# Start of the expert phase on the GpSimd queue: where block 0's gather takes its row list, and how the first three gathers are paced

A Trainium2 kernel in raw Bass, reviewed for correctness before it was run.

## The reference

~~~python
import numpy as np
import jax
import jax.numpy as jnp
def _softmax(x, axis=-1):
    return jax.nn.softmax(x, axis=axis)
def _gelu(x):
    return jax.nn.gelu(x, approximate=True)
def _silu(x):
    return jax.nn.silu(x)
def _sigmoid(x):
    return jax.nn.sigmoid(x)
def _layernorm(x, axis=-1, eps=1e-05):
    m = jnp.mean(x, axis=axis, keepdims=True)
    v = jnp.var(x, axis=axis, keepdims=True)
    return (x - m) / jnp.sqrt(v + eps)
def _scatter_add(tgt, idx, src, axis=0):
    return tgt.at[idx].add(src)
def _segment_sum(src, seg, n):
    return jax.ops.segment_sum(src, seg, n)
kernel_name = 'mk_adaln_ffn_d1_seqx_r4_cf9f3c'
def setup_inputs(seed: int=0):
    np.random.seed(seed)
    _w = jnp.asarray
    def _rec_inputs():
        import jax
        import jax.numpy as jnp
        _rk = jax.random.key(seed)
        x = -0.000125 + 0.9999 * jax.random.normal(jax.random.fold_in(_rk, 1), (128, 64, 256), jnp.float32)
        _lenS = 64 - jax.random.randint(jax.random.fold_in(_rk, 7), (128,), 0, max(1, 64 // 4) + 1, jnp.int32)
        _lenS2 = 64 - jax.random.randint(jax.random.fold_in(_rk, 8), (128,), 0, max(1, 64 // 4) + 1, jnp.int32)
        cond_1024 = 0.00513981 + 1.0024 * jax.random.normal(jax.random.fold_in(_rk, 11), (128, 256), jnp.float32)
        return (x, cond_1024)
    x, cond_1024 = _rec_inputs()
    def _L0_cond_setup():
        import jax, jax.numpy as jnp
        import numpy as np
        IN_FEATURES = 256
        OUT_FEATURES = 256
        BATCH = 32
        SEQ = 256
        EPS = 1e-08
        key = jax.random.key(seed)
        k1, k2, k3 = jax.random.split(key, 3)
        Efou = jax.random.normal(k1, (BATCH, SEQ, IN_FEATURES), dtype=jnp.float32)
        y = jax.random.normal(k2, (BATCH, IN_FEATURES), dtype=jnp.float32)
        weight = jax.random.normal(k3, (IN_FEATURES, OUT_FEATURES), dtype=jnp.float32)
        return {'Efou': Efou, 'y': y, 'weight': weight}
    _L0_cond_all = _L0_cond_setup()
    _L0_cond_in = {k: v for k, v in _L0_cond_all.items() if k in ('weight',)}
    del _L0_cond_all
    def _L0_ffn_setup():
        import jax, jax.numpy as jnp
        import numpy as np
        TOP_K = 2
        CAP_FACTOR = 1.25
        def _gelu(x):
            return 0.5 * x * (1.0 + jnp.tanh(jnp.sqrt(2.0 / jnp.pi) * (x + 0.044715 * x ** 3)))
        key = jax.random.key(seed)
        ks = jax.random.split(key, 6)
        B, S, D, F, E = (4, 512, 256, 1024, 8)
        return {'hidden_states': jax.random.normal(ks[0], (B, S, D), dtype=jnp.float32), 'wr': jax.random.normal(ks[1], (E, D), dtype=jnp.float32) * 0.02, 'w1': jax.random.normal(ks[2], (E, D, F), dtype=jnp.float32) * 0.02, 'b1': jnp.zeros((E, F), dtype=jnp.float32), 'w2': jax.random.normal(ks[3], (E, F, D), dtype=jnp.float32) * 0.02, 'b2': jnp.zeros((E, D), dtype=jnp.float32)}
    _L0_ffn_all = _L0_ffn_setup()
    _L0_ffn_in = {k: v for k, v in _L0_ffn_all.items() if k in ('wr', 'w1', 'b1', 'w2', 'b2')}
    del _L0_ffn_all
    return {'x': x, 'cond_1024': cond_1024, 'L0_cond_weight': _L0_cond_in['weight'], 'L0_ffn_wr': _L0_ffn_in['wr'], 'L0_ffn_w1': _L0_ffn_in['w1'], 'L0_ffn_b1': _L0_ffn_in['b1'], 'L0_ffn_w2': _L0_ffn_in['w2'], 'L0_ffn_b2': _L0_ffn_in['b2']}
def reference(x, cond_1024, L0_cond_weight, L0_ffn_wr, L0_ffn_w1, L0_ffn_b1, L0_ffn_w2, L0_ffn_b2):
    import jax
    import jax.numpy as jnp
    def _L0_cond_ref(Efou, y, weight):
        import jax, jax.numpy as jnp
        import numpy as np
        IN_FEATURES = 256
        OUT_FEATURES = 256
        BATCH = 32
        SEQ = 256
        EPS = 1e-08
        scale = 1.0 / np.sqrt(np.float32(weight.shape[0]))
        ys = y * scale
        d = jax.lax.rsqrt(jnp.einsum('bi,io->bo', ys * ys, weight * weight) + EPS)
        out = jnp.einsum('bsi,io->bso', Efou * ys[:, None, :], weight) * d[:, None, :]
        return out
    def _L0_ffn_ref(hidden_states, wr, w1, b1, w2, b2):
        import jax, jax.numpy as jnp
        import numpy as np
        TOP_K = 2
        CAP_FACTOR = 1.25
        def _gelu(x):
            return 0.5 * x * (1.0 + jnp.tanh(jnp.sqrt(2.0 / jnp.pi) * (x + 0.044715 * x ** 3)))
        B, S, D = hidden_states.shape
        E = wr.shape[0]
        x = hidden_states.reshape(-1, D)
        T = x.shape[0]
        logits = x @ wr.T
        vals, idx = jax.lax.top_k(logits, TOP_K)
        sparse = jnp.full((T, E), -jnp.inf, dtype=logits.dtype)
        sparse = sparse.at[jnp.arange(T)[:, None], idx].set(vals)
        gating = jax.nn.softmax(sparse, axis=-1)
        cap = max(8, int(max(1, T * TOP_K // E) * CAP_FACTOR))
        mask = (idx[:, :, None] == jnp.arange(E)).any(axis=1)
        pos = jnp.cumsum(mask.astype(jnp.int32), axis=0) - 1
        keep = mask & (pos < cap)
        slot = jnp.where(keep, pos, cap)
        e_grid = jnp.broadcast_to(jnp.arange(E)[None, :], (T, E))
        t_grid = jnp.broadcast_to(jnp.arange(T)[:, None], (T, E))
        dispatch = jnp.full((E, cap + 1), T, dtype=jnp.int32)
        dispatch = dispatch.at[e_grid, slot].set(t_grid)[:, :cap]
        x_pad = jnp.concatenate([x, jnp.zeros((1, D), x.dtype)], axis=0)
        g_pad = jnp.concatenate([gating, jnp.zeros((1, E), gating.dtype)], axis=0)
        xg = x_pad[dispatch]
        h = _gelu(jnp.einsum('ecd,edf->ecf', xg, w1) + b1[:, None, :])
        y = jnp.einsum('ecf,efd->ecd', h, w2) + b2[:, None, :]
        g = g_pad[dispatch, jnp.arange(E)[:, None]]
        wy = y * g[..., None]
        out = jax.ops.segment_sum(wy.reshape(-1, D), dispatch.reshape(-1), num_segments=T + 1)[:T]
        return out.reshape(B, S, D)
    x = x + _L0_ffn_ref(_L0_cond_ref(x, cond_1024, L0_cond_weight), L0_ffn_wr, L0_ffn_w1, L0_ffn_b1, L0_ffn_w2, L0_ffn_b2)
    return x
_drawn_inputs = setup_inputs
def setup_inputs(seed=0):
    import zlib
    import numpy as np
    out = dict(_drawn_inputs(seed))
    spreads = {'L0_ffn_b1': (0.0, 0.305), 'L0_ffn_b2': (0.0, 0.1)}
    factors = {}
    for name, (base, spread) in spreads.items():
        noise = np.random.default_rng([zlib.crc32(name.encode()), seed]).standard_normal(out[name].shape)
        drawn = base * np.exp(spread * noise) if base else spread * noise
        out[name] = jnp.asarray(drawn.astype(out[name].dtype))
    for name, factor in factors.items():
        out[name] = (out[name] * factor).astype(out[name].dtype)
    return out
~~~

## The kernel before

This version passed the check below.

~~~python
from contextlib import ExitStack
import numpy as np
import concourse.bass as bass
from concourse import mybir
F32 = mybir.dt.float32
F32R = mybir.dt.float32r
BF16 = mybir.dt.bfloat16
I32 = mybir.dt.int32
ALU = mybir.AluOpType
ACT = mybir.ActivationFunctionType
AX_X = mybir.AxisListType.X
P = 128
B, S, D = 128, 64, 256
E, F, TOP_K = 8, 1024, 2
T = B * S
CAP = max(8, int(max(1, T * TOP_K // E) * 1.25))
KC = D // P
FC = F // P
EPS = 1e-8
TILES = 4
ROWS = TILES * P
GROUPS = T // ROWS
GB = ROWS // S
SUBS = 2
SLOTS = SUBS * P
BLOCKS = CAP // SLOTS
LEAST = 3
TILES_E = CAP // P
COLS = E * TILES_E + SUBS
TABLE = P * COLS
RING = 4
OPEN = 2
assert CAP % SLOTS == 0 and ROWS == 512 and T % (4 * ROWS) == 0
WCOLS = KC * F
PIECE = 512
PIECES = 2 * WCOLS // PIECE
PAD = SUBS * P
NO_SLOT = float(1 << 22)
BIG = 3.0e38
def build(nc, x, cond, w, wr_t, w1, b1_t, w2, b2, ident, tri, expert_low, slot_base, token_ids,
          plan_consts, empty_table, out):
    hidden = nc.dram_tensor("hidden", [T + PAD, D], F32, kind="Internal").ap()
    table = nc.dram_tensor("table", [TABLE, 2], I32, kind="Internal").ap()
    x_rows = x.rearrange("b s d -> (b s) d").rearrange("(g j p) d -> g p j d", j=TILES, p=P)
    out_rows = out[0:T, :].rearrange("(g j p) d -> g p j d", j=TILES, p=P)
    hidden_rows = hidden[0:T, :].rearrange("(g j p) d -> g p j d", j=TILES, p=P)
    table_rows = table.rearrange("(p c) v -> p c v", p=P)
    w1_rows = w1.rearrange("e (k p) f -> e p k f", p=P)
    w2_rows = w2.rearrange("e (c p) d -> e p c d", p=P)
    with ExitStack() as ctx:
        def sb(name, shape, dt=F32):
            return ctx.enter_context(nc.sbuf_tensor("sb_" + name, shape, dt))
        def sem(name):
            return ctx.enter_context(nc.semaphore(name))
        bank = [ctx.enter_context(nc.psum_tensor(f"bank{i}", [P, 512], F32)) for i in range(8)]
        ident_sb = sb("ident", [P, P])
        tri_f = sb("tri_f", [P, P])
        tri_sb = sb("tri", [P, P], BF16)
        ones_sb = sb("ones", [P, P], BF16)
        low_sb = sb("expert_low", [P, E])
        base_sb = sb("slot_base", [P, E])
        ids_sb = sb("ids", [P, T // P], I32)
        cond_sb = sb("cond", [P, D])
        w_sb = sb("w", [P, KC, D])
        wsq_sb = sb("wsq", [P, KC, D])
        wr_sb = sb("wr", [P, KC, E])
        b1_sb = sb("b1", [P, E * FC])
        b2_sb = sb("b2", [P, E * D])
        warm_sb = sb("warm", [P, 1])
        b1_now = [sb(f"b1_now{u}", [P, FC]) for u in range(2)]
        zero_sb = sb("zero", [P, D])
        plan_sb = sb("plan_consts", [P, BLOCKS + (E + 1) * E])
        steps_e = sb("steps_e", [P, E, BLOCKS])
        count_e = sb("count_e", [P, E + 1])
        sums_e = sb("sums_e", [P, E + 1, E])
        before_e = sb("before_e", [P, E + 1])
        plan_f = sb("plan_f", [P, E + 1])
        plan = sb("plan", [P, 2 * (E + 1)], I32)
        ys_t = sb("ys_t", [P, KC, B])
        ysq_t = sb("ysq_t", [P, KC, B])
        var_t = sb("var_t", [P, KC * B])
        root_t = sb("root_t", [P, KC * B])
        tmp_t = sb("tmp_t", [P, KC * B])
        d_t = sb("d_t", [P, KC, B])
        x_sb = [sb(f"x{u}", [P, TILES, D]) for u in range(2)]
        xs_t = sb("xs_t", [P, KC, ROWS])
        hid_t = sb("hid_t", [P, KC, ROWS])
        hid_sb = [sb(f"hid{u}", [P, TILES, D]) for u in range(2)]
        RE = [P, TILES, E]
        logits = sb("logits", RE)
        rest = sb("rest", RE)
        hit = sb("hit", RE)
        first = sb("first", RE)
        second = sb("second", RE)
        mask = sb("mask", RE, BF16)
        before = sb("before", [P, TILES + 1, E], BF16)
        slot_e = sb("slot_e", RE)
        over = sb("over", RE)
        top = sb("top", [P, 2, TILES])
        low = sb("low", [P, 2, TILES])
        gap = sb("gap", [P, TILES])
        ratio = sb("ratio", [P, TILES])
        total = sb("total", [P, TILES])
        picked = sb("picked", [P, 2, TILES, E])
        slot_of = sb("slot_of", [P, 2, TILES], I32)
        low_bits = sb("low_bits", [P, 2, TILES], I32)
        high_bits = sb("high_bits", [P, 2, TILES], I32)
        slots = [sb(f"slots{u}", [P, 2, TILES], I32) for u in range(2)]
        pay = [sb(f"pay{u}", [P, 2, TILES, 2], I32) for u in range(2)]
        w_raw = sb("w_raw", [P, 2 * WCOLS])
        w_hi = [sb(f"w_hi{u}", [P, 2 * WCOLS], F32R) for u in range(2)]
        w_lo = [sb(f"w_lo{u}", [P, 2 * WCOLS], F32R) for u in range(2)]
        table_sb = sb("table", [P, COLS, 2], I32)
        gather_ids = sb("gather_ids", [P, SUBS], I32)
        add_ids = sb("add_ids", [P, SUBS], I32)
        ids_ring = sb("ids_ring", [P, 4 * SUBS], I32)
        xg_first = sb("xg_first", [P, SUBS, D])
        xg = sb("xg", [P, SUBS, D])
        XT = KC * SLOTS
        xt_hi = sb("xt_hi", [P, XT], F32R)
        xt_lo = sb("xt_lo", [P, XT], F32R)
        h_raw = [sb(f"h_raw{i}", [P, SLOTS]) for i in range(RING)]
        h_hi = [sb(f"h_hi{i}", [P, SLOTS], F32R) for i in range(RING)]
        h_lo = [sb(f"h_lo{i}", [P, SLOTS], F32R) for i in range(RING)]
        y_sb = [sb(f"y{s}", [P, D]) for s in range(SUBS)]
        first_in = sem("first_in")
        const_in = sem("const_in")
        late_in = sem("late_in")
        table_empty = sem("table_empty")
        pad_zero = sem("pad_zero")
        set_dve = sem("set_dve")
        set_pe = sem("set_pe")
        set_act = sem("set_act")
        w_loaded = sem("w_loaded")
        x_loaded = [sem(f"x_loaded{u}") for u in range(2)]
        hid_stored = [sem(f"hid_stored{u}") for u in range(2)]
        scattered = [sem(f"scattered{u}") for u in range(2)]
        out_written = sem("out_written")
        added = sem("added")
        y_free = sem("y_free")
        t_done = sem("t_done")
        xs_ready = sem("xs_ready")
        m_done = sem("m_done")
        hid_ready = sem("hid_ready")
        l_done = sem("l_done")
        back_done = sem("back_done")
        hid_copied = sem("hid_copied")
        step = sem("step")
        chain = sem("chain")
        mask_ready = sem("mask_ready")
        pos_done = sem("pos_done")
        gap_ready = sem("gap_ready")
        ratio_ready = sem("ratio_ready")
        pay_ready = sem("pay_ready")
        pool_paced = sem("pool_paced")
        sp_paced = sem("sp_paced")
        bias_now = sem("bias_now")
        totals_done = sem("totals_done")
        plan_step = sem("plan_step")
        plan_ready = sem("plan_ready")
        table_loaded = sem("table_loaded")
        gather_listed = sem("gather_listed")
        add_listed = sem("add_listed")
        gathered = sem("gathered")
        w_hi_done = sem("w_hi_done")
        w_lo_done = sem("w_lo_done")
        xt_hi_done = sem("xt_hi_done")
        xt_ready = sem("xt_ready")
        xt_used = sem("xt_used")
        h_open = sem("h_open")
        gelu_done = sem("gelu_done")
        h_ready = sem("h_ready")
        y_done = sem("y_done")
        y_biased = sem("y_biased")
        y_ready = sem("y_ready")
        CONSTS = 5
        SPLIT_AT = (2, 3, 4, 5)
        assert PIECES == 2 * len(SPLIT_AT) and LEAST > 2 and BLOCKS < 16
        y_bank = [bank[2], bank[3]]
        h_bank = bank[4:8]
        out_filled = 16 * (SUBS + GROUPS)
        PEEL = 4
        def plan_of(eng, e):
            both = eng.value_load(plan[0:1, bass.ds(e, 1)], min_val=0)
            before = both // 16
            return before, before + both % 16 + LEAST
        def all_blocks(eng, less=0):
            at = less * (E + 1) + E
            return eng.value_load(plan[0:1, at:at + 1], min_val=16 * (E - less) * LEAST) // 16
        block = ctx.enter_context(nc.Block())
        @block.sync
        def _(sp):
            sp.dma_start(cond_sb[:, :], cond).then_inc(first_in, 16)
            sp.dma_start(ident_sb[:, :], ident).then_inc(first_in, 16)
            sp.dma_start(w_sb[:, :, :], w.rearrange("(k p) o -> p k o", p=P)).then_inc(first_in, 16)
            sp.dma_start(x_sb[1][:, :, :], x_rows[1, :, :, :]).then_inc(x_loaded[1], 16)
            sp.dma_start(table, empty_table).then_inc(table_empty, 16)
            sp.wait_ge(set_dve, 1)
            for s in range(SUBS):
                rows = slice(T + s * P, T + (s + 1) * P)
                sp.dma_start(hidden[rows, :], zero_sb[:, :]).then_inc(pad_zero, 16)
                sp.dma_start(out[rows, :], zero_sb[:, :]).then_inc(out_written, 16)
            def load_weights(e):
                sp.dma_start(w_raw[:, 0:WCOLS].rearrange("p (k f) -> p k f", k=KC),
                             w1_rows[e, :, :, :]).then_inc(w_loaded, 16)
                sp.dma_start(w_raw[:, WCOLS:2 * WCOLS].rearrange("p (c d) -> p c d", c=FC),
                             w2_rows[e, :, :, :]).then_inc(w_loaded, 16)
            load_weights(0)
            def stage1(g, u, t, refill=True):
                sp.wait_ge(x_loaded[u], 16 * (t + 1))
                sp.dma_start(out_rows[g, :, :, :], x_sb[u][:, :, :]).then_inc(out_written, 16)
                if refill:
                    sp.wait_ge(out_written, 16 * (g + 1 + SUBS))
                    sp.sem_inc(sp_paced)
                    sp.wait_ge(t_done, g + 1)
                    sp.dma_start(x_sb[u][:, :, :], x_rows[g + 2, :, :, :]).then_inc(x_loaded[u], 16)
            with sp.Fori(0, GROUPS // 2 - 1) as t:
                for u in range(2):
                    stage1(t * 2 + u, u, t)
            for g in range(GROUPS - 2, GROUPS):
                stage1(g, g % 2, g // 2, refill=False)
            for u in range(2):
                sp.wait_ge(scattered[u], 16 * 2 * TILES * (GROUPS // 2))
            sp.dma_start(table_sb[:, :, :], table_rows).then_inc(table_loaded, 16)
            with sp.Fori(0, E) as e:
                sp.wait_ge(w_lo_done, PIECES * (e + 1))
                load_weights((e + 1) % E)
            sp.wait_ge(plan_ready, 1)
            n_all = all_blocks(sp)
            sp.wait_ge(added, n_all * (16 * SUBS))
            sp.sem_inc(sp_paced)
            sp.wait_ge(w_loaded, 32 * (E + 1))
            sp.wait_ge(gathered, n_all * (16 * SUBS) + 16 * SUBS)
            sp.sem_inc(sp_paced)
        @block.gpsimd
        def _(pool):
            pool.wait_ge(table_empty, 16)
            def scatter(g, u, t):
                pool.wait_ge(pay_ready, g + 1)
                pool.sem_inc(pool_paced)
                for j in range(TILES):
                    for c in range(TOP_K):
                        pool.indirect_dma_start(
                            table, bass.IndirectOffsetOnAxis(slots[u][:, c, j:j + 1], axis=0),
                            pay[u][:, c, j, :], None, bounds_check=TABLE - 1, oob_is_err=False,
                        ).then_inc(scattered[u], 16)
            with pool.Fori(0, GROUPS // 2) as t:
                for u in range(2):
                    scatter(t * 2 + u, u, t)
            def gather(into=xg):
                for s in range(SUBS):
                    pool.indirect_dma_start(
                        into[:, s, :], None, hidden,
                        bass.IndirectOffsetOnAxis(gather_ids[:, s:s + 1], axis=0),
                    ).then_inc(gathered, 16)
            def list_block(k, tile):
                ids = table_sb[:, bass.ds(tile, SUBS), 0]
                pool.tensor_copy(gather_ids[:, :], ids)
                pool.tensor_copy(ids_ring[:, bass.ds((k % 4) * SUBS, SUBS)], ids).then_inc(gather_listed, 1)
            def add_tile(b, s):
                pool.indirect_dma_start(
                    out, bass.IndirectOffsetOnAxis(add_ids[:, s:s + 1], axis=0),
                    y_sb[s][:, :], None, compute_op=ALU.add,
                ).then_inc(added, 16)
            def adds_landed(b):
                pool.wait_ge(added, b * (16 * SUBS) + 16 * SUBS)
                pool.sem_inc(y_free, SUBS)
            def begin_adds(b):
                pool.wait_ge(y_ready, b * SUBS + 1)
                pool.sem_inc(pool_paced)
                pool.tensor_copy(add_ids[:, :], ids_ring[:, bass.ds((b % 4) * SUBS, SUBS)]).then_inc(add_listed, 1)
                pool.wait_ge(add_listed, b + 1)
                pool.sem_inc(pool_paced)
                add_tile(b, 0)
            def end_adds(b):
                pool.wait_ge(y_ready, b * SUBS + 2)
                pool.sem_inc(pool_paced)
                add_tile(b, 1)
                adds_landed(b)
            def one_block(b, tile):
                k = b + 3
                begin_adds(b)
                pool.wait_ge(t_done, GROUPS + k)
                pool.sem_inc(pool_paced)
                list_block(k, tile)
                pool.wait_ge(gather_listed, k + 1)
                pool.sem_inc(pool_paced)
                gather()
                end_adds(b)
            pool.wait_ge(pad_zero, 16 * SUBS)
            for u in range(2):
                pool.wait_ge(hid_stored[u], 16 * (GROUPS // 2))
            pool.sem_inc(y_free, SUBS)
            pool.wait_ge(table_loaded, 16)
            for k in range(3):
                if k == 1:
                    pool.wait_ge(gathered, 16 * SUBS)
                if k == 2:
                    pool.wait_ge(t_done, GROUPS + k)
                list_block(k, k * SUBS)
                pool.wait_ge(gather_listed, k + 1)
                gather(xg if k else xg_first)
            pool.wait_ge(out_written, out_filled)
            pool.wait_ge(plan_ready, 1)
            _, end = plan_of(pool, 0)
            with pool.Fori(0, end - 3) as b:
                one_block(b, (b + 3) * SUBS)
            with pool.Fori(1, E) as e:
                both = pool.value_load(plan[0:1, bass.ds(e + (E + 1), 1)], min_val=0)
                start = both // 16
                with pool.Fori(start, start + both % 16 + LEAST) as b:
                    one_block(b, e * TILES_E + (b - start) * SUBS)
            rest = all_blocks(pool, less=1)
            one_block(rest, E * TILES_E)
            for i in (1, 2):
                begin_adds(rest + i)
                end_adds(rest + i)
        @block.tensor
        def _(pe):
            def transpose_x(u, count):
                pe.wait_ge(x_loaded[u], count)
                for k in range(KC):
                    for j in range(TILES):
                        mm = pe.transpose(bank[k][:, j * P:(j + 1) * P], x_sb[u][:, j, k * P:(k + 1) * P],
                                          ident_sb[:, :])
                mm.then_inc(t_done, 1)
            pe.wait_ge(first_in, 16 * 3)
            for k in range(KC):
                last = pe.transpose(bank[7][:, k * P:(k + 1) * P], cond_sb[:, k * P:(k + 1) * P], ident_sb[:, :])
            last.then_inc(set_pe, 1)
            transpose_x(0, 16)
            pe.wait_ge(set_dve, 6)
            for o in range(KC):
                for k in range(KC):
                    last = pe.matmul(bank[6][:, o * B:(o + 1) * B], wsq_sb[:, k, o * P:(o + 1) * P],
                                     ysq_t[:, k, :], start=(k == 0), stop=(k == KC - 1))
            last.then_inc(set_pe, 1)
            def positions(g):
                pe.wait_ge(mask_ready, g + 1)
                pe.matmul(bank[7][:, 0:TILES * E], tri_sb[:, :], mask[:, :, :].rearrange("p j e -> p (j e)"),
                          start=True, stop=False)
                pe.matmul(bank[7][:, 0:TILES * E], ones_sb[:, :],
                          before[:, 0:TILES, :].rearrange("p j e -> p (j e)"),
                          start=False, stop=True).then_inc(pos_done, 1)
            def stage1(g, u, t, more=True):
                pe.wait_ge(xs_ready, KC * (g + 1))
                for o in range(KC):
                    for k in range(KC):
                        mm = pe.matmul(bank[2 + o][:, :], w_sb[:, k, o * P:(o + 1) * P], xs_t[:, k, :],
                                       start=(k == 0), stop=(k == KC - 1))
                    mm.then_inc(m_done, 1)
                if not (isinstance(g, int) and g == 0):
                    positions(g - 1)
                if more:
                    transpose_x(1 - u, 16 * (t + u + 1))
                pe.wait_ge(hid_ready, KC * (g + 1))
                for j in range(TILES):
                    for k in range(KC):
                        mm = pe.matmul(bank[6][:, j * E:(j + 1) * E], hid_t[:, k, j * P:(j + 1) * P],
                                       wr_sb[:, k, :], start=(k == 0), stop=(k == KC - 1))
                mm.then_inc(l_done, 1)
                if not (isinstance(g, int) and g == 0):
                    pe.wait_ge(hid_copied, 2 * g)
                for j in range(TILES):
                    for k in range(KC):
                        mm = pe.transpose(bank[4 + j // 2][:, (j % 2) * D + k * P:(j % 2) * D + (k + 1) * P],
                                          hid_t[:, k, j * P:(j + 1) * P], ident_sb[:, :])
                mm.then_inc(back_done, 1)
            for g in range(2):
                stage1(g, g, 0)
            with pe.Fori(1, GROUPS // 2 - 1) as t:
                for u in range(2):
                    stage1(t * 2 + u, u, t)
            for g in range(GROUPS - 2, GROUPS):
                stage1(g, g % 2, g // 2, more=(g < GROUPS - 1))
            positions(GROUPS - 1)
            pe.matmul(bank[6][:, 0:E], ones_sb[:, :], before[:, TILES, :], start=True, stop=True)\
                .then_inc(totals_done, 1)
            def transpose_block(b, rows=xg):
                pe.wait_ge(gathered, b * (16 * SUBS) + 16 * SUBS)
                for k in range(KC):
                    for s in range(SUBS):
                        mm = pe.transpose(bank[0][:, k * SLOTS + s * P:k * SLOTS + (s + 1) * P],
                                          rows[:, s, k * P:(k + 1) * P], ident_sb[:, :])
                mm.then_inc(t_done, 1)
            def first_product(u, f):
                h = h_bank[f % RING][:, 0:SLOTS]
                for k in range(KC):
                    cols = slice(k * F + f * P, k * F + (f + 1) * P)
                    rows = slice(k * SLOTS, (k + 1) * SLOTS)
                    pe.matmul(h, w_hi[u][:, cols], xt_hi[:, rows], start=(k == 0), stop=False)
                    pe.matmul(h, w_hi[u][:, cols], xt_lo[:, rows], start=False, stop=False)
                    mm = pe.matmul(h, w_lo[u][:, cols], xt_hi[:, rows], start=False, stop=(k == KC - 1))
                if f == FC - 1:
                    mm.then_inc(xt_used, 1)
                if f < RING:
                    mm.then_inc(h_open, 1)
            def second_product(u, f):
                cols = slice(WCOLS + f * D, WCOLS + (f + 1) * D)
                for s in range(SUBS):
                    hi = h_hi[f % RING][:, s * P:(s + 1) * P]
                    lo = h_lo[f % RING][:, s * P:(s + 1) * P]
                    y = y_bank[s][:, 0:D]
                    pe.matmul(y, hi, w_hi[u][:, cols], start=(f == 0), stop=False)
                    pe.matmul(y, hi, w_lo[u][:, cols], start=False, stop=False)
                    mm = pe.matmul(y, lo, w_hi[u][:, cols], start=False, stop=(f == FC - 1))
                    if f == FC - 1:
                        mm.then_inc(y_done, 1)
                if f < FC - RING:
                    mm.then_inc(h_open, 1)
            def one_block(u, u_next, b, weights=None):
                first_product(u, 2)
                first_product(u, 3)
                transpose_block(b + 1)
                pe.wait_ge(h_ready, b * FC + 1)
                first_product(u, 4)
                pe.wait_ge(h_ready, b * FC + 2)
                second_product(u, 0)
                first_product(u, 5)
                second_product(u, 1)
                pe.wait_ge(h_ready, b * FC + 4)
                first_product(u, 6)
                second_product(u, 2)
                first_product(u, 7)
                second_product(u, 3)
                pe.wait_ge(h_ready, b * FC + 6)
                second_product(u, 4)
                second_product(u, 5)
                if weights is not None:
                    pe.wait_ge(w_lo_done, weights)
                pe.wait_ge(xt_ready, b + 2)
                first_product(u_next, 0)
                pe.wait_ge(h_ready, b * FC + 8)
                second_product(u, 6)
                first_product(u_next, 1)
                second_product(u, 7)
            transpose_block(0, xg_first)
            pe.wait_ge(w_lo_done, PIECES)
            pe.wait_ge(xt_ready, 1)
            for f in range(OPEN):
                first_product(0, f)
            pe.wait_ge(plan_ready, 1)
            with pe.Fori(0, E // 2) as pair:
                for u in range(2):
                    start, end = plan_of(pe, pair * 2 + u)
                    with pe.Fori(start, end - 1) as b:
                        one_block(u, u, b)
                    one_block(u, 1 - u, end - 1, PIECES * (pair * 2 + u + 2))
        @block.scalar
        def _(act):
            act.dma_start(x_sb[0][:, :, :], x_rows[0, :, :, :]).then_inc(x_loaded[0], 16)
            act.dma_start(wr_sb[:, :, :], wr_t.rearrange("(k p) e -> p k e", p=P)).then_inc(const_in, 16)
            for tile, src in ((low_sb, expert_low), (tri_f, tri), (base_sb, slot_base), (ids_sb, token_ids)):
                act.dma_start(tile[:, :], src).then_inc(const_in, 16)
            act.wait_ge(set_dve, 7)
            act.activation(root_t[:, :], var_t[:, :], ACT.Sqrt).then_inc(set_act, 1)
            def split_piece(u, i, n_loaded):
                if i == 0:
                    act.wait_ge(w_loaded, n_loaded)
                cols = slice(i * PIECE, (i + 1) * PIECE)
                act.copy(w_hi[u][:, cols], w_raw[:, cols]).then_inc(w_hi_done, 1)
            def stage1(g, u, t):
                act.wait_ge(back_done, g + 1)
                if not (isinstance(t, int) and t == 0):
                    act.wait_ge(hid_stored[u], 16 * t)
                for h in range(2):
                    act.copy(hid_sb[u][:, 2 * h:2 * h + 2, :].rearrange("p j d -> p (j d)"),
                             bank[4 + h][:, :]).then_inc(hid_copied, 1)
                act.wait_ge(hid_copied, 2 * (g + 1))
                act.dma_start(hidden_rows[g, :, :, :], hid_sb[u][:, :, :]).then_inc(hid_stored[u], 16)
                act.wait_ge(gap_ready, g + 1)
                act.activation(ratio[:, :], gap[:, :], ACT.Exp).then_inc(ratio_ready, 1)
            for g in range(2):
                stage1(g, g, 0)
            with act.Fori(1, GROUPS // 2) as t:
                for u in range(2):
                    stage1(t * 2 + u, u, t)
            def split_rows():
                act.copy(xt_hi[:, :], bank[0][:, :]).then_inc(xt_hi_done, 1)
            for i in range(PIECES):
                split_piece(0, i, 32)
            for tile, src in ((plan_sb, plan_consts), (b1_sb, b1_t),
                              (b2_sb, b2.rearrange("e d -> (e d)").partition_broadcast(P))):
                act.dma_start(tile[:, :], src).then_inc(late_in, 16)
            act.wait_ge(late_in, 16 * 3)
            act.activation(warm_sb[:, :], zero_sb[:, 0:1], ACT.Gelu_apprx_tanh)
            act.wait_ge(t_done, GROUPS + 1)
            split_rows()
            act.wait_ge(plan_ready, 1)
            def gelu(u, b, f):
                act.wait_ge(h_open, b * FC + (f + 1))
                for h in (h_raw, h_hi):
                    ins = act.activation(h[f % RING][:, :], h_bank[f % RING][:, 0:SLOTS], ACT.Gelu_apprx_tanh,
                                         bias=b1_now[u][:, f:f + 1])
                ins.then_inc(gelu_done, 1)
            def one_block(u, e, b, piece0):
                for f in range(FC):
                    gelu(u, b, f)
                    if f == 6:
                        act.wait_ge(xt_used, b + 1)
                        split_rows()
                    if piece0 is not None and f in SPLIT_AT:
                        split_piece(1 - u, piece0 + SPLIT_AT.index(f), 32 * (e + 2))
            with act.Fori(0, E // 2) as pair:
                for u in range(2):
                    e = pair * 2 + u
                    act.copy(b1_now[u][:, :], b1_sb[:, bass.ds(e * FC, FC)]).then_inc(bias_now, 1)
                    act.wait_ge(bias_now, e + 1)
                    start, end = plan_of(act, e)
                    for j in range(2):
                        one_block(u, e, start + j, j * len(SPLIT_AT))
                    with act.Fori(start + 2, end) as b:
                        one_block(u, e, b, None)
            n_all = all_blocks(act)
            for f in range(2):
                gelu(0, n_all, f)
        @block.vector
        def _(dve):
            def by_batch(tile, k, g):
                return tile[:, k, bass.ds(g * GB, GB)].unsqueeze(2).to_broadcast([P, GB, S])
            def scale_x(g):
                dve.wait_ge(t_done, g + 1)
                for k in range(KC):
                    dve.tensor_tensor(xs_t[:, k, :].rearrange("p (b s) -> p b s", s=S),
                                      bank[k][:, :].rearrange("p (b s) -> p b s", s=S),
                                      by_batch(ys_t, k, g), ALU.mult).then_inc(xs_ready, 1)
            dve.memset(zero_sb[:, :], 0.0).then_inc(set_dve, 1)
            dve.memset(ones_sb[:, :], 1.0)
            dve.memset(before[:, :, :], 0.0)
            dve.wait_ge(first_in, 16 * 3)
            scale = 1.0 / float(np.sqrt(np.float32(D)))
            dve.tensor_tensor(wsq_sb[:, :, :], w_sb[:, :, :], w_sb[:, :, :], ALU.mult).then_inc(set_dve, 1)
            dve.wait_ge(set_pe, 1)
            ys_flat = ys_t[:, :, :].rearrange("p k b -> p (k b)")
            ysq_flat = ysq_t[:, :, :].rearrange("p k b -> p (k b)")
            d_flat = d_t[:, :, :].rearrange("p k b -> p (k b)")
            dve.tensor_scalar(ys_flat, bank[7][:, 0:KC * B], scale, None, ALU.mult).then_inc(set_dve, 1)
            dve.wait_ge(set_dve, 3)
            dve.tensor_tensor(ysq_flat, ys_flat, ys_flat, ALU.mult).then_inc(set_dve, 3)
            scale_x(0)
            dve.wait_ge(set_pe, 2)
            dve.tensor_scalar(var_t[:, :], bank[6][:, 0:KC * B], EPS, None, ALU.add).then_inc(set_dve, 1)
            dve.wait_ge(set_act, 1)
            dve.reciprocal(root_t[:, :], root_t[:, :]).then_inc(set_dve, 1)
            dve.wait_ge(set_dve, 8)
            dve.tensor_tensor(tmp_t[:, :], root_t[:, :], root_t[:, :], ALU.mult).then_inc(set_dve, 1)
            dve.wait_ge(set_dve, 9)
            dve.tensor_tensor(tmp_t[:, :], tmp_t[:, :], var_t[:, :], ALU.mult).then_inc(set_dve, 1)
            dve.wait_ge(set_dve, 10)
            dve.tensor_scalar(tmp_t[:, :], tmp_t[:, :], -0.5, 1.5, ALU.mult, ALU.add).then_inc(set_dve, 1)
            dve.wait_ge(set_dve, 11)
            dve.tensor_tensor(d_flat, tmp_t[:, :], root_t[:, :], ALU.mult).then_inc(set_dve, 1)
            dve.wait_ge(set_dve, 12)
            def split_piece(u, i, count):
                cols = slice(i * PIECE, (i + 1) * PIECE)
                dve.wait_ge(w_hi_done, count)
                dve.tensor_tensor(w_lo[u][:, cols], w_raw[:, cols], w_hi[u][:, cols].bitcast(F32),
                                  ALU.subtract).then_inc(w_lo_done, 1)
            dve.wait_ge(const_in, 16 * CONSTS)
            dve.tensor_copy(tri_sb[:, :], tri_f[:, :]).then_inc(set_dve, 1)
            STEPS = 20
            low3 = low_sb[:, :].unsqueeze(1).to_broadcast(RE)
            base3 = base_sb[:, :].unsqueeze(1).to_broadcast(RE)
            def over_e(a):
                return a.unsqueeze(2).to_broadcast(RE)
            def scale_hidden(g):
                for o in range(KC):
                    dve.wait_ge(m_done, KC * g + (o + 1))
                    dve.tensor_tensor(hid_t[:, o, :].rearrange("p (b s) -> p b s", s=S),
                                      bank[2 + o][:, :].rearrange("p (b s) -> p b s", s=S),
                                      by_batch(d_t, o, g), ALU.mult).then_inc(hid_ready, 1)
            def route(g, u, t, choose=True, list_last=True):
                count = [0]
                def mark(ins):
                    count[0] += 1
                    ins.then_inc(step, 1)
                    return count[0]
                def after(n):
                    dve.wait_ge(step, g * STEPS + n)
                def begin_list():
                    dve.wait_ge(pos_done, g)
                    pos = bank[7][:, 0:TILES * E].rearrange("p (j e) -> p j e", e=E)
                    dve.tensor_scalar(over[:, :, :], pos, float(CAP), NO_SLOT, ALU.is_gt, ALU.mult)
                    n = mark(dve.tensor_tensor(slot_e[:, :, :], pos, base3, ALU.add))
                    dve.tensor_copy(before[:, 0, :], before[:, TILES, :])
                    dve.wait_ge(ratio_ready, g)
                    m = mark(dve.tensor_scalar(total[:, :], ratio[:, :], 1.0, None, ALU.add))
                    after(n)
                    n = mark(dve.tensor_tensor(slot_e[:, :, :], slot_e[:, :, :], over[:, :, :], ALU.add))
                    after(m)
                    m = mark(dve.reciprocal(total[:, :], total[:, :]))
                    if not (isinstance(t, int) and t == 0):
                        dve.wait_ge(scattered[u], (16 * TOP_K * TILES) * t)
                    for c in range(TOP_K):
                        dve.tensor_copy(pay[u][:, c, :, 0], ids_sb[:, bass.ds((g - 1) * TILES, TILES)])
                    after(n)
                    dve.tensor_tensor(picked[:, 0, :, :], first[:, :, :], slot_e[:, :, :], ALU.mult)
                    n = mark(dve.tensor_tensor(picked[:, 1, :, :], second[:, :, :], slot_e[:, :, :], ALU.mult))
                    return n, m
                def whole(make, *args):
                    with nc.allow_low_precision(reason="whole numbers below 2**24"):
                        return make(*args)
                if list_last:
                    n, m = begin_list()
                if choose:
                    dve.wait_ge(l_done, g + 1)
                    one = mark(dve.tensor_copy(logits[:, :, :].rearrange("p j e -> p (j e)"), bank[6][:, 0:TILES * E]))
                if list_last:
                    after(m)
                    gates = pay[u].bitcast(F32)
                    dve.tensor_copy(gates[:, 0, :, 1], total[:, :])
                    dve.tensor_tensor(gates[:, 1, :, 1], total[:, :], ratio[:, :], ALU.mult)
                if choose:
                    after(one)
                    one = mark(dve.tensor_reduce(top[:, 0, :], logits[:, :, :], AX_X, ALU.max))
                if list_last:
                    after(n)
                    n = mark(whole(dve.tensor_reduce, slot_of[:, :, :], picked[:, :, :, :], AX_X, ALU.add))
                if choose:
                    after(one)
                    one = mark(dve.tensor_tensor(hit[:, :, :], logits[:, :, :], over_e(top[:, 0, :]), ALU.is_equal))
                if list_last:
                    after(n)
                    dve.tensor_scalar(low_bits[:, :, :], slot_of[:, :, :], P - 1, None, ALU.bitwise_and)
                    n = mark(dve.tensor_scalar(high_bits[:, :, :], slot_of[:, :, :], P.bit_length() - 1, None,
                                               ALU.arith_shift_right))
                if choose:
                    after(one)
                    one = mark(dve.tensor_tensor(hit[:, :, :], hit[:, :, :], low3, ALU.mult))
                if list_last:
                    after(n)
                    whole(dve.scalar_tensor_tensor, slots[u][:, :, :], low_bits[:, :, :], float(COLS),
                          high_bits[:, :, :], ALU.mult, ALU.add).then_inc(pay_ready, 1)
                if not choose:
                    return
                after(one)
                one = mark(dve.tensor_reduce(low[:, 0, :], hit[:, :, :], AX_X, ALU.min))
                after(one)
                one = mark(dve.tensor_tensor(first[:, :, :], low3, over_e(low[:, 0, :]), ALU.is_equal))
                after(one)
                one = mark(dve.scalar_tensor_tensor(rest[:, :, :], first[:, :, :], -BIG, logits[:, :, :],
                                                    ALU.mult, ALU.add))
                after(one)
                one = mark(dve.tensor_reduce(top[:, 1, :], rest[:, :, :], AX_X, ALU.max))
                after(one)
                one = mark(dve.tensor_tensor(hit[:, :, :], rest[:, :, :], over_e(top[:, 1, :]), ALU.is_equal))
                dve.tensor_tensor(gap[:, :], top[:, 1, :], top[:, 0, :], ALU.subtract).then_inc(gap_ready, 1)
                after(one)
                one = mark(dve.tensor_tensor(hit[:, :, :], hit[:, :, :], low3, ALU.mult))
                after(one)
                one = mark(dve.tensor_reduce(low[:, 1, :], hit[:, :, :], AX_X, ALU.min))
                after(one)
                one = mark(dve.tensor_tensor(second[:, :, :], low3, over_e(low[:, 1, :]), ALU.is_equal))
                after(one)
                one = mark(dve.tensor_tensor(mask[:, :, :], first[:, :, :], second[:, :, :], ALU.add))
                after(one)
                for j in range(TILES):
                    ins = dve.tensor_tensor(before[:, j + 1, :], before[:, j, :], mask[:, j, :], ALU.add)
                    if j < TILES - 1:
                        ins.then_inc(chain, 1)
                        dve.wait_ge(chain, g * (TILES - 1) + (j + 1))
                if STEPS > count[0]:
                    dve.sem_inc(step, STEPS - count[0])
                ins.then_inc(mask_ready, 1)
            def stage1(g, u, t, more=True):
                scale_hidden(g)
                if more:
                    scale_x(g + 1)
                route(g, 1 - u, t - 1 + u, list_last=not (isinstance(g, int) and g == 0))
            for g in range(PEEL):
                stage1(g, g % 2, g // 2)
            with dve.Fori(PEEL // 2, GROUPS // 2 - 1) as t:
                for u in range(2):
                    stage1(t * 2 + u, u, t)
            for g in range(GROUPS - 2, GROUPS):
                stage1(g, g % 2, g // 2, more=(g < GROUPS - 1))
            route(GROUPS, (GROUPS - 1) % 2, (GROUPS - 1) // 2, choose=False)
            dve.wait_ge(late_in, 16 * 3)
            dve.wait_ge(totals_done, 1)
            dve.tensor_tensor(steps_e[:, :, :], bank[6][:, 0:E].unsqueeze(2).to_broadcast([P, E, BLOCKS]),
                              plan_sb[:, 0:BLOCKS].unsqueeze(1).to_broadcast([P, E, BLOCKS]),
                              ALU.is_gt).then_inc(plan_step, 1)
            dve.wait_ge(plan_step, 1)
            dve.tensor_reduce(count_e[:, 0:E], steps_e[:, :, :], AX_X, ALU.add)
            dve.memset(count_e[:, E:E + 1], 0.0).then_inc(plan_step, 1)
            dve.wait_ge(plan_step, 2)
            dve.tensor_scalar(count_e[:, 0:E], count_e[:, 0:E], float(LEAST), None, ALU.max).then_inc(plan_step, 1)
            dve.wait_ge(plan_step, 3)
            dve.tensor_tensor(sums_e[:, :, :], count_e[:, 0:E].unsqueeze(1).to_broadcast([P, E + 1, E]),
                              plan_sb[:, BLOCKS:].rearrange("p (a e) -> p a e", e=E),
                              ALU.mult).then_inc(plan_step, 1)
            dve.wait_ge(plan_step, 4)
            dve.tensor_reduce(before_e[:, :], sums_e[:, :, :], AX_X, ALU.add).then_inc(plan_step, 1)
            dve.tensor_scalar(count_e[:, 0:E], count_e[:, 0:E], -float(LEAST), None, ALU.add).then_inc(plan_step, 1)
            dve.wait_ge(plan_step, 6)
            with nc.allow_low_precision(reason="whole numbers below 2**24"):
                dve.scalar_tensor_tensor(plan[:, 0:E + 1], before_e[:, :], 16.0, count_e[:, :], ALU.mult, ALU.add)
                dve.scalar_tensor_tensor(plan_f[:, :], before_e[:, :], 16.0, count_e[:, :],
                                         ALU.mult, ALU.add).then_inc(plan_step, 1)
                dve.wait_ge(plan_step, 7)
                dve.tensor_scalar(plan[:, E + 1:], plan_f[:, :], -16.0 * LEAST, None, ALU.add).then_inc(plan_ready, 1)
            def split_rows(b):
                dve.wait_ge(xt_hi_done, b + 1)
                dve.tensor_tensor(xt_lo[:, :], bank[0][:, :], xt_hi[:, :].bitcast(F32), ALU.subtract).then_inc(xt_ready, 1)
            def split_chunk(b, f):
                dve.wait_ge(gelu_done, b * FC + (f + 1))
                dve.tensor_tensor(h_lo[f % RING][:, :], h_raw[f % RING][:, :],
                                  h_hi[f % RING][:, :].bitcast(F32), ALU.subtract).then_inc(h_ready, 1)
            for i in range(PIECES):
                split_piece(0, i, i + 1)
            split_rows(0)
            dve.wait_ge(plan_ready, 1)
            for f in range(2):
                split_chunk(0, f)
            def one_block(u, e, b, tile, piece0):
                for f in range(2, FC):
                    split_chunk(b, f)
                    if f == 6:
                        split_rows(b + 1)
                    if piece0 is not None and f in SPLIT_AT:
                        i = piece0 + SPLIT_AT.index(f)
                        split_piece(1 - u, i, PIECES * (e + 1) + (i + 1))
                split_chunk(b + 1, 0)
                for s in range(SUBS):
                    dve.wait_ge(y_free, b * SUBS + (s + 1))
                    dve.wait_ge(y_done, b * SUBS + (s + 1))
                    dve.tensor_tensor(y_sb[s][:, :], y_bank[s][:, 0:D], b2_sb[:, bass.ds(e * D, D)],
                                      ALU.add).then_inc(y_biased, 1)
                split_chunk(b + 1, 1)
                for s in range(SUBS):
                    dve.wait_ge(y_biased, b * SUBS + (s + 1))
                    dve.tensor_scalar(y_sb[s][:, :], y_sb[s][:, :],
                                      table_sb.bitcast(F32)[:, bass.ds(tile + s, 1), 1],
                                      None, ALU.mult).then_inc(y_ready, 1)
            with dve.Fori(0, E // 2) as pair:
                for u in range(2):
                    e = pair * 2 + u
                    start, end = plan_of(dve, e)
                    for j in range(2):
                        one_block(u, e, start + j, e * TILES_E + j * SUBS, j * len(SPLIT_AT))
                    with dve.Fori(start + 2, end) as b:
                        one_block(u, e, b, e * TILES_E + (b - start) * SUBS, None)
def constants():
    p = np.arange(P)
    empty = np.zeros((TABLE, 2), np.int32)
    empty[:, 0] = T + np.arange(TABLE) // COLS + P * (np.arange(TABLE) % COLS % SUBS)
    more_than = np.arange(BLOCKS) * SLOTS
    earlier = np.arange(E)[None, :] < np.arange(E + 1)[:, None]
    return {
        "ident": np.eye(P, dtype=np.float32),
        "tri": (p[:, None] <= p[None, :]).astype(np.float32),
        "expert_low": np.tile(np.arange(E, dtype=np.float32) - E, (P, 1)),
        "slot_base": np.tile(np.arange(E, dtype=np.float32) * CAP - 1, (P, 1)),
        "token_ids": (np.arange(T // P, dtype=np.int32)[None, :] * P + p[:, None].astype(np.int32)),
        "plan_consts": np.tile(np.concatenate([more_than, earlier.ravel()]).astype(np.float32), (P, 1)),
        "empty_table": empty,
    }
def kernel(x, cond_1024, L0_cond_weight, L0_ffn_wr, L0_ffn_w1, L0_ffn_b1, L0_ffn_w2, L0_ffn_b2):
    import concourse.bacc as bacc
    from concourse.bass_utils import run_bass_kernel_spmd
    arrays = {
        "x": x,
        "cond": cond_1024,
        "w": L0_cond_weight,
        "wr_t": np.asarray(L0_ffn_wr).T,
        "w1": L0_ffn_w1,
        "b1_t": np.asarray(L0_ffn_b1).reshape(E, FC, P).transpose(2, 0, 1).reshape(P, E * FC),
        "w2": L0_ffn_w2,
        "b2": L0_ffn_b2,
        **constants(),
    }
    arrays = {f"in_{k}": np.ascontiguousarray(v) for k, v in arrays.items()}
    nc = bacc.Bacc("TRN2", target_bir_lowering=False, num_devices=1)
    args = [nc.dram_tensor(k, v.shape, mybir.dt.from_np(v.dtype), kind="ExternalInput").ap()
            for k, v in arrays.items()]
    out = nc.dram_tensor("out_rows", (T + PAD, D), F32, kind="ExternalOutput").ap()
    build(nc, *args, out)
    r = run_bass_kernel_spmd(nc, [arrays], core_ids=[0])
    return r.results[0]["out_rows"][:T].reshape(B, S, D)
~~~

## The change

The first three token blocks are gathered from `hidden` before the steady block loop begins. Block 0 now reads its row numbers directly from `ids_ring`, whose first two columns hold them anyway, so `gather_ids` is first written for block 1. With no list shared between the two blocks, and with `xg_first` and `xg` as separate destinations, GpSimd need not wait for block 0's rows before it lists and issues block 1. The two gathers overlap, which shortens the way into the first matmuls.

~~~diff
--- before.py
+++ after.py
@@ -246,13 +246,13 @@
                         ).then_inc(scattered[u], 16)
             with pool.Fori(0, GROUPS // 2) as t:
                 for u in range(2):
                     scatter(t * 2 + u, u, t)
-            def gather(into=xg):
+            def gather(into=xg, block_ids=gather_ids):
                 for s in range(SUBS):
                     pool.indirect_dma_start(
                         into[:, s, :], None, hidden,
-                        bass.IndirectOffsetOnAxis(gather_ids[:, s:s + 1], axis=0),
+                        bass.IndirectOffsetOnAxis(block_ids[:, s:s + 1], axis=0),
                     ).then_inc(gathered, 16)
             def list_block(k, tile):
                 ids = table_sb[:, bass.ds(tile, SUBS), 0]
                 pool.tensor_copy(gather_ids[:, :], ids)
@@ -291,16 +291,17 @@
             for u in range(2):
                 pool.wait_ge(hid_stored[u], 16 * (GROUPS // 2))
             pool.sem_inc(y_free, SUBS)
             pool.wait_ge(table_loaded, 16)
-            for k in range(3):
-                if k == 1:
-                    pool.wait_ge(gathered, 16 * SUBS)
+            pool.tensor_copy(ids_ring[:, 0:SUBS], table_sb[:, 0:SUBS, 0]).then_inc(gather_listed, 1)
+            pool.wait_ge(gather_listed, 1)
+            gather(xg_first, ids_ring)
+            for k in range(1, 3):
                 if k == 2:
                     pool.wait_ge(t_done, GROUPS + k)
                 list_block(k, k * SUBS)
                 pool.wait_ge(gather_listed, k + 1)
-                gather(xg if k else xg_first)
+                gather()
             pool.wait_ge(out_written, out_filled)
             pool.wait_ge(plan_ready, 1)
             _, end = plan_of(pool, 0)
             with pool.Fori(0, end - 3) as b:
~~~

## The check

The check is the build for the chip, then a run in the instruction-level simulator with its race detector on. The run must end, and the outputs must be finite and agree with the reference within bounds. The ways it can end:

A. it passes
B. a data race: two accesses to the same memory (SBUF, PSUM or DRAM) that nothing orders, a PSUM bank conflict among them
C. a semaphore race: a wait that different increments can meet, or an increment or clear that is not ordered with a wait and can change what the wait sees
D. deadlock or hang: instructions wait on each other for ever, whether the build finds the cycle, the simulator stops, or the run times out
E. NaN or inf turns up in an output or on the way
F. wrong values: finite, but they differ from the reference by more than the check allows
G. a read of memory that was never written or still holds another tile's data, or an access out of bounds
H. the build refuses the kernel: no space, an operand or instruction that the hardware rules do not allow, or a check of the builder such as low-precision accumulation
I. the chip stops the program with an error

## The review, before the run

**`gathered`, the riskiest object.** Each block adds 32 to it, from two indirect DMAs of 16 each. PE waits in `transpose_block` with `pe.wait_ge(gathered, b * (16 * SUBS) + 16 * SUBS)`, which is 32 for block 0 and 64 for block 1.

In the old version `pool.wait_ge(gathered, 16 * SUBS)` stood between block 0's gathers and block 1's. It protected `gather_ids`, and it also meant that no block 1 increment could exist until the count had reached 32.

In the new version GpSimd issues block 0's two gathers. It then runs two small copies in `list_block(1, 2)`, waits for `gather_listed` 2, and issues block 1's two gathers. Neither `gathered` nor `t_done` is waited on in between. Four DMAs worth 64 can be in flight while PE waits for 32.

The 32 can then be made of 16 from block 0's `s = 0` and 16 from block 1's `s = 0`, or of partial engine counts from all four. PE would transpose `xg_first[:, 1, :]` before it has landed.

The Trainium skill's DMA page warns of this case: completions on one queue are not ordered, and two in-flight DMAs that share a semaphore can satisfy the earlier wait too soon. Issue through the same GpSimd queue does not supply the missing order.

**Other uses of `gathered`.** Block 2 is issued after `pool.wait_ge(t_done, GROUPS + k)` with `k = 2`. PE has by then passed its wait for 64, so that wait is unambiguous. Each loop gather waits for `t_done` in the same way. SP's closing wait is for the full total. Only PE's wait for block 0 is exposed.

**Other DMA semaphores, for comparison.** `x_loaded[u]`, `hid_stored[u]` and `scattered[u]` are split by buffer. The waits on `out_written`, `w_loaded` and `added` ask for everything issued so far. The kernel otherwise never waits at an intermediate count with later increments in flight.

**`ids_ring`.** Columns 0:2 are written by the new copy, and `pool.wait_ge(gather_listed, 1)` orders the gather's reads behind it. `list_block(1, 2)` writes columns 2:4, which are disjoint. Columns 0:2 are next written for `k = 4`, after `t_done` has reached `GROUPS + 4`. That implies block 0's gather has ended. `begin_adds(0)` still finds block 0's rows there.

**`gather_ids`.** Its first write is now for block 1, so no earlier DMA reads it. The write for block 2 follows `t_done >= GROUPS + 2`, which needs both block 1 gathers complete. This is safe.

**`xg_first` and `xg`.** Blocks 0 and 1 have different destinations, so no write overlaps another. Block 2 overwrites `xg` only after PE's transpose of block 1. The unsafe access is PE's read of `xg_first`, through the weak wait.

**`gather_listed`.** It gets one increment for block 0, then one per `list_block`. The waits are for 1, 2, 3 and then `k + 1`, so every count matches and nothing hangs.

**Shapes and dtypes.** `table_sb[:, 0:SUBS, 0]` and `ids_ring[:, 0:SUBS]` are both [128, 2] int32. `block_ids[:, s:s + 1]` is a static [128, 1] list like the former one. Nothing new can exceed bounds.

**Numerics, PSUM and weights.** These are unchanged.

**Least trust.** The wait for 32 in `transpose_block(0, xg_first)` deserves the least trust, because the removed GpSimd wait was the only thing that kept block 1's increments away from it. A checker that follows which increments can meet a wait should name the semaphore before any wrong value shows. If it reports memory first, the pair would be a gather's write to `xg_first` against PE's transpose. If it treats the single software queue as completing in order, the version passes.

Chances: A 0.20, B 0.08, C 0.67, D 0.01, E 0.01, F 0.01, G 0.01, H 0.01, I 0.00.

Forecast: C.

## The result

The version failed with a semaphore race.

~~~text
SemaphoreRace: PE (I-854) waits for semaphore $141 gathered >= 32, which can be met by Pool (I-238) (incremented it to 16), Pool (I-241) (incremented it to 32) and also by Pool (I-247) (incremented it to 48), Pool (I-250) (incremented it to 64): on hardware the wait may pass after either.
~~~

## The repair

A later version passed the same check. Against the failing version:

~~~diff
--- before.py
+++ after.py
@@ -161,6 +161,7 @@
         table_loaded = sem("table_loaded")
         gather_listed = sem("gather_listed")
         add_listed = sem("add_listed")
+        gathered_first = sem("gathered_first")
         gathered = sem("gathered")
         w_hi_done = sem("w_hi_done")
         w_lo_done = sem("w_lo_done")
@@ -230,7 +231,7 @@
             sp.wait_ge(added, n_all * (16 * SUBS))
             sp.sem_inc(sp_paced)
             sp.wait_ge(w_loaded, 32 * (E + 1))
-            sp.wait_ge(gathered, n_all * (16 * SUBS) + 16 * SUBS)
+            sp.wait_ge(gathered, n_all * (16 * SUBS))
             sp.sem_inc(sp_paced)
         @block.gpsimd
         def _(pool):
@@ -247,12 +248,12 @@
             with pool.Fori(0, GROUPS // 2) as t:
                 for u in range(2):
                     scatter(t * 2 + u, u, t)
-            def gather(into=xg, block_ids=gather_ids):
+            def gather(into=xg, block_ids=gather_ids, landed=gathered):
                 for s in range(SUBS):
                     pool.indirect_dma_start(
                         into[:, s, :], None, hidden,
                         bass.IndirectOffsetOnAxis(block_ids[:, s:s + 1], axis=0),
-                    ).then_inc(gathered, 16)
+                    ).then_inc(landed, 16)
             def list_block(k, tile):
                 ids = table_sb[:, bass.ds(tile, SUBS), 0]
                 pool.tensor_copy(gather_ids[:, :], ids)
@@ -294,7 +295,7 @@
             pool.wait_ge(table_loaded, 16)
             pool.tensor_copy(ids_ring[:, 0:SUBS], table_sb[:, 0:SUBS, 0]).then_inc(gather_listed, 1)
             pool.wait_ge(gather_listed, 1)
-            gather(xg_first, ids_ring)
+            gather(xg_first, ids_ring, gathered_first)
             for k in range(1, 3):
                 if k == 2:
                     pool.wait_ge(t_done, GROUPS + k)
@@ -377,8 +378,7 @@
             positions(GROUPS - 1)
             pe.matmul(bank[6][:, 0:E], ones_sb[:, :], before[:, TILES, :], start=True, stop=True)\
                 .then_inc(totals_done, 1)
-            def transpose_block(b, rows=xg):
-                pe.wait_ge(gathered, b * (16 * SUBS) + 16 * SUBS)
+            def transpose_block(rows=xg):
                 for k in range(KC):
                     for s in range(SUBS):
                         mm = pe.transpose(bank[0][:, k * SLOTS + s * P:k * SLOTS + (s + 1) * P],
@@ -412,7 +412,8 @@
             def one_block(u, u_next, b, weights=None):
                 first_product(u, 2)
                 first_product(u, 3)
-                transpose_block(b + 1)
+                pe.wait_ge(gathered, b * (16 * SUBS) + 16 * SUBS)
+                transpose_block()
                 pe.wait_ge(h_ready, b * FC + 1)
                 first_product(u, 4)
                 pe.wait_ge(h_ready, b * FC + 2)
@@ -435,7 +436,8 @@
                 second_product(u, 6)
                 first_product(u_next, 1)
                 second_product(u, 7)
-            transpose_block(0, xg_first)
+            pe.wait_ge(gathered_first, 16 * SUBS)
+            transpose_block(xg_first)
             pe.wait_ge(w_lo_done, PIECES)
             pe.wait_ge(xt_ready, 1)
             for f in range(OPEN):
~~~

## Which parts matter

Each of these was run through the same check:

- only the part of the repair at lines 164 to 164 (from `gathered = sem("gathered")`) of the failing version: failed with a semaphore race, as before
- only the part of the repair at lines 233 to 233 (from `sp.wait_ge(gathered, n_all * (16 * SUBS) + 16 * SUBS)`) of the failing version: failed with a semaphore race, as before
- only the part of the repair at lines 250 to 255 (from `def gather(into=xg, block_ids=gather_ids):`) of the failing version: failed with a semaphore race, as before
- the repair without its part at lines 233 to 233 (from `sp.wait_ge(gathered, n_all * (16 * SUBS) + 16 * SUBS)`) of the failing version: deadlocked ("DeadlockException: Deadlock detected! / simulate(): machine quiescent with 5 timeline(s) still parked — deadlock: /   core 0 I-160: parked on SemWait { wait: SyncWait { sync_type: semaphore, id: 142, ant_name: Some("gathered"), wait_mode: sem_ge_reg, wait_value: None, wait_reg: Some("SP_tmp_157") }, receive_overhead_ns: 0 }")
- the repair without its part at lines 297 to 297 (from `gather(xg_first, ids_ring)`) of the failing version: deadlocked ("DeadlockException: Deadlock detected! / simulate(): machine quiescent with 17 timeline(s) still parked — deadlock: /   core 0 I-1534: parked on SemWait { wait: SyncWait { sync_type: semaphore, id: 118, ant_name: Some("t_done"), wait_mode: sem_ge_imm, wait_value: Some(17), wait_reg: None }, receive_overhead_ns: 8 }")

## Why

**The fault.** PE's first wait of the expert phase is `transpose_block(0, xg_first)`, which runs `pe.wait_ge(gathered, b * (16 * SUBS) + 16 * SUBS)` with b = 0, so it waits for 32. Block 0's two gathers raise `gathered` by 16 each.

Before the change, `pool.wait_ge(gathered, 16 * SUBS)` at k == 1 stood between block 0's gathers and block 1's. It guarded `gather_ids`. It also kept block 1's increments from existing until the count had reached 32.

The change moved block 0's list to `ids_ring` and dropped that wait. GpSimd now issues block 0's pair, runs `list_block(1, 2)`, waits only on `gather_listed`, and issues block 1's pair on the same semaphore. Four DMAs worth 64 can be in flight while PE waits for 32.

**The message.** Pool I-238 and I-241 bring the count to 16 and 32, so they are block 0's two gathers. I-247 and I-250 bring it to 48 and 64, so they are block 1's two. Nothing on GpSimd makes the second pair wait until the first has landed, so either pair can help meet the 32 at PE's I-854.

Block 2 adds no such doubt. Its gathers follow `pool.wait_ge(t_done, GROUPS + k)` with k = 2, and PE raises `t_done` to 18 only after its wait for 64.

**What the repair does.** Block 0's gathers now increment `gathered_first`, and PE waits for 32 on that semaphore. Only those two DMAs ever increment it.

On `gathered`, block 1's pair supplies the first 32, and `one_block` waits for `b * (16 * SUBS) + 16 * SUBS` before transposing block b + 1. Each later pair is issued only after a `t_done` that follows the previous wait. This cures the fault, because no increment from block 1 can reach the wait for block 0. The overlap of the two gathers stays.

**What the runs of parts show.** The new semaphore alone, SP's changed count alone, and the new `landed` parameter alone each leave the race. The default for `landed` is still `gathered`, so that part alone changes no increment.

Without line 297, block 0's gathers still raise `gathered`, while PE waits on `gathered_first`, which nothing raises. PE's `pe.wait_ge(gathered_first, 16 * SUBS)` stands before the transposes that raise `t_done` to 17. The printed waiter for `t_done` 17 matches ACT's `act.wait_ge(t_done, GROUPS + 1)`, since GROUPS is 16. ACT waits for PE, and PE waits for an increment that no engine issues.

Line 233 has no part in the race, but the split requires it. Pool issues three opening gathers and then `one_block` for b = 0 to n_all - 3, which makes n_all + 1 blocks. With block 0 counted elsewhere, `gathered` ends at n_all × 32. SP's closing wait for 32 more than that can never be met, and the run without line 233 parks there.

**What is open.** The three PE pieces were not left out one at a time. Putting the GpSimd wait for 32 back, with block 0 still reading `ids_ring`, should also remove the ambiguity but give up the overlap; not run. No run shows a wrong value from this fault.

## On a chip

It could do harm on a chip. The Trainium skill's DMA page says that each of the 16 engines posts its own +1 and that two in-flight DMAs on one semaphore can satisfy the earlier wait before its data has landed. By that arithmetic, eight engines finished with all four gathers give 32 while the other eight have posted nothing, so PE could transpose parts of `xg_first` that were never written; no chip run is shown.

## The review in hindsight

The forecast was right. The deciding step was to list what GpSimd waits on between the two pairs of gathers: "Neither `gathered` nor `t_done` is waited on in between." With 32 and 64 worked out, that gives the tool's message. The review also saw that the removed wait had a second job besides guarding `gather_ids`, and that block 2 and the later gathers remain paced by `t_done`.

One example is weaker than the conclusion. The review said 32 could come from "16 from block 0's `s = 0` and 16 from block 1's `s = 0`". The DMA page makes each increment a strongly ordered write, landing after every earlier write from that engine. If the gathers reach each engine in issue order, block 1's +1 there would follow block 0's second +1, so that exact mix is doubtful on a chip. The review's other case, "partial engine counts from all four", is the one that holds.

## What to carry to other kernels

When a change drops a wait because one buffer no longer needs it, list everything else that wait held back, above all the increments of later DMAs on the same semaphore. For each wait at an intermediate count, add up all the increments that can have been issued by the time it passes, those already landed and those still in flight. If they come to more than the awaited count and nothing makes the later transfers wait until the awaited ones have landed, keep the two groups apart, for example by a wait between them on the issuing engine or by a semaphore for each group. Then recount every wait on the old semaphore, including the closing total: leaving that one unchanged hung the run here.
